# A change to a kernel

A Trainium2 kernel in raw Bass. Each change is traced through the code before it is run; then its result is given, and at the end why.

## The inputs

From the reference program:

~~~python
kernel_name = 'mk_gnn_resnorm_d4_gnn_r64_9af2a5'
~~~

The reference program's inputs, by name, type and shape:

~~~text
x: float32 [10000, 512]
src: int32 [2500]
dst: int32 [2500]
edge_attr_20: float32 [2500, 20]
edge_attr_4: float32 [2500, 4]
edge_attr_64: float32 [2500, 64]
edge_weight: float32 [2500]
L0_gnn_W1: float32 [1088, 512]
L0_gnn_b1: float32 [512]
L0_gnn_W2: float32 [512, 512]
L0_gnn_b2: float32 [512]
L0_gnn_W3: float32 [1024, 512]
L0_gnn_b3: float32 [512]
L0_gnn_W4: float32 [512, 512]
L0_gnn_b4: float32 [512]
L0_gnn_gamma: float32 [512]
L0_gnn_beta: float32 [512]
L1_gnn_W_l: float32 [512, 512]
L1_gnn_b_l: float32 [512]
L1_gnn_W_r: float32 [512, 512]
L1_gnn_gamma: float32 [512]
L1_gnn_beta: float32 [512]
L2_gnn_w_in2f_s: float32 [128, 32]
L2_gnn_w_in2f_v: float32 [128, 32]
L2_gnn_W1: float32 [20, 32]
L2_gnn_b1: float32 [32]
L2_gnn_W2: float32 [32, 192]
L2_gnn_b2: float32 [192]
L2_gnn_w_f2o1_s: float32 [64, 128]
L2_gnn_w_f2o1_v: float32 [64, 128]
L2_gnn_w_f2o2_s: float32 [128, 128]
L2_gnn_w_f2o2_v: float32 [128, 128]
L3_gnn_W: float32 [512, 1536]
~~~

## The kernel

This version passes the check below. Parts that the changes do not touch are left out, as marked.

~~~python
from contextlib import ExitStack, contextmanager
import numpy as np
import concourse.bass as bass
from concourse import mybir
F32 = mybir.dt.float32
I32 = mybir.dt.int32
ALU = mybir.AluOpType
ACT = mybir.ActivationFunctionType
AX_X = mybir.AxisListType.X
P = 128
N = 10000
D = 512
KB = D // P
E = 2500
EDGE_TILES = -(-E // P)
# ... lines 16 to 18 left out
NODE_TILES = ROWS // P
LAST_VALID_TILE = N // P
GROUP = 4
GROUPS = EDGE_TILES // GROUP
# ... lines 23 to 25 left out
HEADS = 8
HD = D // HEADS
ATT = D + HEADS
LN_EPS = 1e-5
PLAIN_BUFS = 0
PAIRS = NODE_TILES // 2
STATE = ATT + HEADS
# ... lines 33 to 40 left out
def message_phase(nc, k):
    with phase(nc, "m_") as (sb, ps, sem), ExitStack() as ctx:
# ... lines 43 to 90 left out
        slots = []
        for it in range(GROUPS + 2):
            slots += [(0, it, q) for q in range(GROUP) if it < GROUPS]
            slots += [(1, it - 1, q) for q in range(GROUP) if it >= 1]
        chunk = {}
        for layer, g, q in slots:
            if g < GROUPS:
                chunk[layer, g, q] = len(chunk)
        CHUNKS = len(chunk)
        STEPS = CHUNKS // GROUPS
# ... lines 101 to 104 left out
        def _(sp):
# ... lines 106 to 134 left out
        def _(pool):
# ... lines 136 to 164 left out
            for layer, g, q in slots:
# ... lines 166 to 176 left out
        def _(pe):
# ... lines 178 to 212 left out
            for layer, g, q in slots:
                if g < GROUPS:
# ... lines 215 to 236 left out
                    if c % STEPS == 1:
                        filter_hidden(c // STEPS)
                    if c % STEPS == 5:
                        filter_output(c // STEPS)
# ... lines 241 to 256 left out
        def _(act):
# ... lines 258 to 303 left out
            for layer, g, q in slots:
# ... lines 305 to 325 left out
                if g < GROUPS and chunk[layer, g, q] % STEPS == 2:
                    filter_logarithms(chunk[layer, g, q] // STEPS)
            sum_out(EDGE_TILES - 1)
        @block.vector
        def _(dve):
            order = [slot for slot in slots if slot in chunk]
# ... lines 332 to 411 left out
            for layer, g, q in slots:
                if g < GROUPS:
# ... lines 414 to 428 left out
                    for _ in range(COUNTS[c % STEPS]):
                        count(counts)
                        counts += 1
                    if c % STEPS == 2:
                        filter_positive(c // STEPS)
                    if c % STEPS == 3:
                        filter_softplus(c // STEPS)
                    if c % STEPS >= 6:
                        first = GROUP * (c // STEPS) + 2 * (c % STEPS - 6)
# ... lines 438 to 466 left out
def dense_phase(nc, k):
    k.state = nc.dram_tensor("state", [ROWS, STATE], F32).ap()
    k.aw_rows = nc.dram_tensor("aw_rows", [EDGE_TILES, P * HEADS], F32).ap()
    with phase(nc, "d_") as (sb, ps, sem), ExitStack() as ctx:
# ... lines 471 to 511 left out
        def _(sp):
# ... lines 513 to 541 left out
        def _(pe):
# ... lines 543 to 585 left out
        def _(act):
# ... lines 587 to 638 left out
        def _(dve):
# ... lines 640 to 698 left out
        def _(pool):
# ... lines 700 to 731 left out
def aggregate_phase(nc, k):
    with phase(nc, "a_") as (sb, ps, sem), ExitStack() as ctx:
# ... lines 734 to 749 left out
        def _(sp):
# ... lines 751 to 754 left out
        def _(pool):
# ... lines 756 to 778 left out
        def _(pe):
# ... lines 780 to 815 left out
        def _(act):
# ... lines 817 to 842 left out
        def _(dve):
# ... lines 844 to 858 left out
                correct(1, square[t % 2][:, :], k.minus_share[:, t:t + 1])
            for t in range(EDGE_TILES):
                dve.wait_ge(new_in[t % 4], 16 * (t // 4 + 1))
                correct(0, k.dst_rows_sb[:, t, :], k.share[:, t:t + 1])
                dve.wait_ge(new_sq, t + 1)
                correct(1, square[t % 2][:, :], k.share[:, t:t + 1])
            dve.wait_ge(summed, 1)
            dve.wait_ge(w_in, 64)
            n = [0]
            def step(ins):
                n[0] += 1
                ins.then_inc(fin, 1)
                dve.wait_ge(fin, n[0])
            step(nc.vector.tensor_scalar(mean[:, :], p_sum[:, :], 1.0 / N, None, ALU.mult))
            step(nc.vector.tensor_tensor(tmp[:, :], mean[:, :], mean[:, :], ALU.mult))
            step(nc.vector.scalar_tensor_tensor(out=var[:, :], in0=p_sq[:, :], scalar=1.0 / N, in1=tmp[:, :],
                                                op0=ALU.mult, op1=ALU.subtract))
            step(nc.vector.tensor_scalar(var[:, :], var[:, :], 0.0, LN_EPS, ALU.max, ALU.add))
            ident = k.ident[:, :].rearrange("p (a f) -> p a f", a=1).to_broadcast([P, KB, P])
            tmp3 = tmp[:, :].rearrange("p (c f) -> p c f", c=KB)
            step(nc.vector.tensor_tensor(tmp3, var[:, :].rearrange("p (c f) -> p c f", c=KB), ident, ALU.mult))
            step(nc.vector.tensor_reduce(compact[:, :], tmp3, AX_X, ALU.add))
            dve.wait_ge(power_done, 1)
            nc.vector.tensor_tensor(diag[:, :].rearrange("p (c f) -> p c f", c=KB), ident,
                                    power[:, :].rearrange("p (c a) -> p c a", a=1).to_broadcast([P, KB, P]),
                                    ALU.mult).then_inc(diag_done, 1)
            dve.wait_ge(power_spread, 1)
            step(nc.vector.tensor_tensor(k.bn_scale[:, :], p_T[0][:, :], gamma[:, :], ALU.mult))
            step(nc.vector.tensor_tensor(mean[:, :], mean[:, :], bl[:, :], ALU.add))
            step(nc.vector.tensor_tensor(mean[:, :], bl[:, :], mean[:, :], ALU.subtract))
            step(nc.vector.tensor_tensor(mean[:, :], mean[:, :], k.bn_scale[:, :], ALU.mult))
            step(nc.vector.tensor_tensor(k.bn_shift[:, :], mean[:, :], beta[:, :], ALU.add))
def tail_buffers(nc, k):
    k.tail = ExitStack()
    sb = lambda name, shape: k.tail.enter_context(nc.sbuf_tensor("pair_" + name, shape, F32, side="right"))
    sem = lambda name: k.tail.enter_context(nc.semaphore("pair_" + name))
    two = lambda name, shape: [sb(f"{name}{i}", shape) for i in range(2)]
    k.pair_p, k.pair_x1, k.pair_rows = (two(n, [P, 2, D]) for n in ("p", "x1", "rows"))
    k.pair_stats, k.pair_mv = two("stats", [P, 2, 6]), two("mv", [P, 2, 2])
    k.pair_neg, k.pair_rstd, k.pair_shift = (two(n, [P, 2]) for n in ("neg", "rstd", "shift"))
    k.eps = sb("eps", [P, 2])
    k.eps_set = sem("eps_set")
    k.pair_p_in, k.pair_x1_in, k.pair_gone = (
        [sem(f"{n}{i}") for i in range(2)] for n in ("p_in", "x1_in", "gone"))
    k.pair_scaled, k.pair_shifted, k.pair_leaky, k.pair_y, k.pair_st, k.pair_moments, k.pair_ready, k.pair_sc, k.pair_out = (
        sem(n) for n in ("scaled", "shifted", "leaky", "y", "st", "moments", "ready", "sc", "out"))
def norm_factors(norms):
    return (1.0, LN_EPS) if norms == 1 else (1.0 + LN_EPS + LN_EPS ** 2, LN_EPS ** 3)
def set_eps(nc, k, pool):
    nc.gpsimd.memset(k.eps[:, 0:1], norm_factors(1)[1]).then_inc(k.eps_set, 1)
    nc.gpsimd.memset(k.eps[:, 1:2], norm_factors(3)[1]).then_inc(k.eps_set, 1)
def reciprocal_deviation(nc, k, act, var, neg_mean, rstd, shift, done, base, norms=1):
    n = var.shape[-1]
    col = 0 if norms == 1 else 1
    nc.scalar.activation(rstd, var, ACT.Ln, bias=k.eps[:, col:col + 1], scale=norm_factors(norms)[0]).then_inc(done, 1)
    act.wait_ge(done, base + 1)
    nc.scalar.activation(rstd, rstd, ACT.Exp, scale=-0.5).then_inc(done, 1)
    act.wait_ge(done, base + 2)
    for i in range(n):
# ... lines 918 to 924 stand in the diff
    b, rows = j % 2, slice(j * 2 * P, (j + 1) * 2 * P)
    if j >= 2:
        sp.wait_ge(k.pair_y, j - 1)
    sp.dma_start(k.pair_p[b][:, :, :], k.p[rows, :].rearrange("(p a) d -> p a d", a=2)).then_inc(k.pair_p_in[b], 16)
    sp.dma_start(k.pair_x1[b][:, :, :], k.x1[rows, :].rearrange("(p a) d -> p a d", a=2)).then_inc(k.pair_x1_in[b], 16)
def pair_store(nc, k, sp, j):
    b, rows = j % 2, slice(j * 2 * P, (j + 1) * 2 * P)
    sp.wait_ge(k.pair_out, 2 * (j + 1))
    sp.dma_start(k.out[rows, :].rearrange("(p a) d -> p a d", a=2), k.pair_rows[b][:, :, :]).then_inc(k.pair_gone[b], 16)
def pair_leaky(nc, k, dve, j):
    b = j % 2
    a = k.pair_p[b][:, :, :]
    wide = lambda row: row[:, :].rearrange("p (a d) -> p a d", a=1).to_broadcast([P, 2, D])
    dve.wait_ge(k.pair_p_in[b], 16 * (j // 2 + 1))
    nc.vector.tensor_tensor(a, a, wide(k.bn_scale), ALU.mult).then_inc(k.pair_scaled, 1)
    dve.wait_ge(k.pair_scaled, j + 1)
    nc.vector.tensor_tensor(a, a, wide(k.bn_shift), ALU.add).then_inc(k.pair_shifted, 1)
    dve.wait_ge(k.pair_shifted, j + 1)
    nc.vector.scalar_tensor_tensor(out=a, in0=a, scalar=0.01, in1=a, op0=ALU.mult, op1=ALU.max
                                   ).then_inc(k.pair_leaky, 1)
def pair_moments(nc, k, dve, j):
    b = j % 2
    dve.wait_ge(k.pair_leaky, j + 1)
    dve.wait_ge(k.pair_x1_in[b], 16 * (j // 2 + 1))
    if j >= 2:
        dve.wait_ge(k.pair_gone[b], 16 * (j // 2))
    nc.vector.scalar_tensor_tensor(out=k.pair_rows[b][:, :, :], in0=k.pair_x1[b][:, :, :], scalar=2.0,
                                   in1=k.pair_p[b][:, :, :], op0=ALU.mult, op1=ALU.add).then_inc(k.pair_y, 1)
    dve.wait_ge(k.pair_y, j + 1)
    for s in range(2):
        nc.vector.bn_stats(k.pair_stats[b][:, s, :], k.pair_rows[b][:, s, :]).then_inc(k.pair_st, 1)
    for s in range(2):
        dve.wait_ge(k.pair_st, 2 * j + s + 1)
        nc.vector.bn_aggr(k.pair_mv[b][:, s, :], k.pair_stats[b][:, s, :]).then_inc(k.pair_moments, 1)
    dve.wait_ge(k.pair_moments, 2 * j + 2)
    nc.vector.tensor_scalar(k.pair_neg[b][:, :], k.pair_mv[b][:, :, 0], -1.0, None, ALU.mult).then_inc(k.pair_ready, 1)
def pair_normalise(nc, k, act, j):
    b = j % 2
    act.wait_ge(k.pair_ready, j + 1)
    reciprocal_deviation(nc, k, act, k.pair_mv[b][:, :, 1], k.pair_neg[b], k.pair_rstd[b][:, :], k.pair_shift[b],
                         k.pair_sc, 4 * j, norms=3)
    for s in range(2):
        row = k.pair_rows[b][:, s, :]
        nc.scalar.activation(row, row, ACT.Identity, bias=k.pair_shift[b][:, s:s + 1],
                             scale=k.pair_rstd[b][:, s:s + 1]).then_inc(k.pair_out, 1)
def edge_rows_phase(nc, k):
    tail_buffers(nc, k)
    with phase(nc, "e_") as (sb, ps, sem), ExitStack() as ctx:
        T = EDGE_TILES
        ws, wv = sb("ws", [P, F]), sb("wv", [P, F])
        other = [sb(f"other{i}", [P, D]) for i in range(4)]
        a, y = ([sb(f"{n}{i}", [P, 2, D]) for i in range(2)] for n in ("a", "y"))
        featT = [sb(f"featT{i}", [P, D]) for i in range(2)]
        stats, mv = ([sb(f"{n}{i}", [P, 2, w]) for i in range(2)] for n, w in (("stats", 6), ("mv", 2)))
        neg, rstd, shift = ([sb(f"{n}{i}", [P, 2]) for i in range(2)] for n in ("neg", "rstd", "shift"))
        edge, part, tile_sum = ([sb(f"{n}{i}", [P, w]) for i in range(2)]
                                for n, w in (("edge", 8 * F), ("part", 3 * F), ("tile_sum", 8 * F)))
        p_T, p_F, p_S = ([ps(f"p_{n}{i}", [P, D]) for i in range(2)] for n in "TFS")
        w_in = sem("w_in")
# ... lines 984 to 994 left out
        def _(sp):
# ... lines 996 to 998 left out
        def _(pool):
# ... lines 1000 to 1025 left out
        def _(dve):
# ... lines 1027 to 1085 left out
        def _(act):
# ... lines 1087 to 1089 left out
                reciprocal_deviation(nc, k, act, mv[b][:, :, 1], neg[b], rstd[b][:, :], shift[b], sc, 4 * t)
                for s in range(2):
                    nc.scalar.activation(rows_of(2 * t + s), y[b][:, s, :], ACT.Identity, bias=shift[b][:, s:s + 1],
                                         scale=rstd[b][:, s:s + 1]).then_inc(x2_done, 1)
            def turn_out(t):
                act.wait_ge(turned, t + 1)
                if t >= 2:
                    act.wait_ge(feat, t - 1)
                nc.scalar.activation(featT[t % 2][:, :], p_T[t % 2][:, :], ACT.Copy).then_inc(turned_out, 1)
            def sum_out(t):
                act.wait_ge(s_done, t + 1)
                if t >= 2:
                    act.wait_ge(scattered, 16 * (t - 1))
                nc.scalar.activation(tile_sum[t % 2][:, :], p_S[t % 2][:, 0:8 * F], ACT.Copy).then_inc(s_out, 1)
            nc.scalar.preload_act_table_set(ACT_SET)
            act.wait_ge(k.eps_set, 2)
            for t in range(T + 1):
                if t < T:
                    x2_rows(t)
                    turn_out(t)
                if t:
                    sum_out(t - 1)
        @block.tensor
        def _(pe):
            def turn(t):
                pe.wait_ge(x2_done, 2 * t + 1)
                if t >= 2:
                    pe.wait_ge(turned_out, t - 1)
                x2 = k.dst_rows_sb[:, t, :]
                vector = x2[:, B:].rearrange("p (b c) -> p c b", c=3)
                for c in range(4):
                    last = nc.tensor.transpose(p_T[t % 2][:, c * P:(c + 1) * P],
                                               x2[:, 0:B] if c == 0 else vector[:, c - 1, :], k.ident[:, :])
                last.then_inc(turned, 1)
            def features(t):
                pe.wait_ge(turned_out, t + 1)
                if t >= 2:
                    pe.wait_ge(edge_done, t - 1)
                for c in range(4):
                    last = nc.tensor.matmul(p_F[t % 2][:, c * F:(c + 1) * F], featT[t % 2][:, c * P:(c + 1) * P],
                                            (ws if c == 0 else wv)[:, :], start=True, stop=True)
                last.then_inc(feat, 1)
            def tile_sums(t):
                pe.wait_ge(s_part, t + 1)
                pe.wait_ge(v_part, t + 1)
                pe.wait_ge(edge_done, t + 1)
                if t >= 2:
                    pe.wait_ge(s_out, t - 1)
                nc.tensor.matmul(p_S[t % 2][:, 0:8 * F], k.same_src[:, t, :], edge[t % 2][:, :], start=True, stop=True
                                 ).then_inc(s_done, 1)
            pe.wait_ge(w_in, 32)
            for u in range(T + 1):
                if u < T:
                    turn(u)
                    features(u)
                if u:
                    tile_sums(u - 1)
def equivariant_phase(nc, k):
    pass
def scores_phase(nc, k):
# ... lines 1150 to 1156 stand in the diff
        outT = [sb(f"outT{i}", [P, 2, D]) for i in range(2)]
        logs, pos = (sb(n, [P, 2, B]) for n in ("logs", "pos"))
        y = [sb(f"y{i}", [P, 2, D]) for i in range(2)]
# ... lines 1160 to 1166 stand in the diff
            "p (h e) -> p h e", h=HEADS)
        away = sb("away", [P, P])
        less, both = sb("less", [P, HEADS]), sb("both", [P, HEADS, HD + 1])
        old = [sb(f"old{i}", [P, STATE + HEADS]) for i in range(2)]
        new, part = sb("new", [P, STATE]), sb("part", [P, HEADS, HD + 1])
        fall, factor = sb("fall", [P, 2, HEADS]), sb("factor", [P, 2, HEADS])
        p_T = [ps(f"p_T{i}", [P, D]) for i in range(2)]
        p_O, p_R, p_qv, p_k = (ps("p_" + n, [P, D]) for n in ("O", "R", "qv", "k"))
        p_S = ps("p_S", [P, 2, D])
        w_in, w2_scaled = sem("w_in"), sem("w2_scaled")
        sums_in = [sem(f"sums_in{i}") for i in range(AHEAD)]
        turned, turned_out, first_done, first_out, logs_done, pos_done, ssp_done, second_done, y_done = (
            sem(n) for n in ("turned", "turned_out", "first", "first_out", "logs", "pos", "ssp", "second", "y"))
        st, mv_done, ready, sc, x3_done = (sem(n) for n in ("st", "mv", "ready", "sc", "x3"))
        q_done, q_out, k_done, prod_done, aw_done, aw_out, spread_in, away_done, cand_done, top_done, less_done = (
            sem(n) for n in ("q_done", "q_out", "k_done", "prod", "aw", "aw_out", "spread_in", "away", "cand", "top",
                             "less"))
        weighed, v_done, vw_done, s_done, old_in, new_top, fall_done, factors, scaled, part_done, merged, gone = (
            sem(n) for n in ("weighed", "v_done", "vw", "s_done", "old_in", "new_top", "fall", "factors", "scaled",
                             "part", "merged", "gone"))
        HERE = plain_plan(STEPS)
        def rows_of(t, s):
            return (k.src_rows_sb, k.dst_rows_sb)[s][:, t, :]
        def state_parts(buf):
            return buf[:, 0:ATT].rearrange("p (h f) -> p h f", h=HEADS)
        def turn_number(step, place):
            before = 0
            for i in range(step):
                before += 2 * (0 <= i - 2 < T) + 2 * (i < T)
            if place >= 2:
                return before + 2 * (0 <= step - 2 < T) + place - 2
            return before + place
        block = ctx.enter_context(nc.Block())
        @block.sync
        def _(sp):
            for out, w in ((w1s, k.L2_o1s), (w1v, k.L2_o1v), (w2s, k.L2_o2s), (w2v, k.L2_o2v)):
                sp.dma_start(out[:, :], w).then_inc(w_in, 16)
            pair_load(nc, k, sp, 0)
            pair_load(nc, k, sp, 1)
            sp.dma_start(k.wqk, k.L3_W[:, 0:2 * D].rearrange("(c p) n -> p c n", p=P)).then_inc(k.wqk_in, 16)
# ... lines 1207 to 1227 stand in the diff
            for b in range(2):
                sp.wait_ge(k.pair_gone[b], 16 * (PAIRS // 2))
        @block.gpsimd
        def _(pool):
            def gather_sums(u):
                if u >= AHEAD:
                    n = turn_number((u - AHEAD) // 2, 2 + u % 2)
                    pool.wait_ge(turned, n + 1)
                pool.indirect_dma_start(sums[u % AHEAD][:, :], None, k.sum2[:, :],
                                        at_rows(k.index[:, u % 2, u // 2:u // 2 + 1])).then_inc(sums_in[u % AHEAD], 16)
            def gather_state(t):
                if t:
                    pool.wait_ge(gone, 16 * t)
                pool.indirect_dma_start(old[t % 2][:, 0:STATE], None, k.state[:, :],
                                        at_rows(k.index[:, 0, t:t + 1])).then_inc(old_in, 16)
            def scatter_state(t):
                pool.wait_ge(merged, t + 1)
                pool.indirect_dma_start(k.state[:, :], at_rows(k.unique[:, 0, t:t + 1]), new[:, :], None
                                        ).then_inc(gone, 16)
            for u in range(AHEAD):
                gather_sums(u)
            gather_state(0)
            for step in range(STEPS):
                for u in (2 * step + AHEAD, 2 * step + AHEAD + 1):
                    if u < 2 * T:
                        gather_sums(u)
                t = step - 4
                if 0 <= t < T:
                    scatter_state(t)
                    if t + 1 < T:
                        gather_state(t + 1)
            pool.wait_ge(gone, 16 * T)
        @block.tensor
        def _(pe):
            def turn_sums(t, s):
                u, n = 2 * t + s, turn_number(t, 2 + s)
                pe.wait_ge(sums_in[u % AHEAD], 16 * (u // AHEAD + 1))
                if n >= 2:
                    pe.wait_ge(turned_out, n - 1)
                for c in range(4):
                    last = nc.tensor.transpose(p_T[n % 2][0:2 * F, c * P:(c + 1) * P],
                                               sums[u % AHEAD][:, c * 2 * F:(c + 1) * 2 * F], k.ident[:, :])
                last.then_inc(turned, 1)
            def turn_x3(t, s):
                n = turn_number(t + 2, s)
                pe.wait_ge(x3_done, 2 * t + s + 1)
                if n >= 2:
                    pe.wait_ge(turned_out, n - 1)
                for c in range(KB):
                    last = nc.tensor.transpose(p_T[n % 2][:, c * P:(c + 1) * P],
                                               rows_of(t, s)[:, c * P:(c + 1) * P], k.ident[:, :])
                last.then_inc(turned, 1)
            def first(t, s):
                u = 2 * t + s
                pe.wait_ge(turned_out, turn_number(t, 2 + s) + 1)
                if u:
                    pe.wait_ge(first_out, u)
                nc.tensor.matmul(p_O[:, 0:P], w1s[:, :], sumT[s][:, 0, :], start=True, stop=True)
                nc.tensor.matmul(p_O[:, P:D], w1v[:, :], sumT[s][:, 1:4, :].rearrange("k c n -> k (c n)"),
# ... lines 1287 to 1321 left out
            def tile_sums(t):
# ... lines 1323 to 1326 left out
                for half in range(2):
                    hs = slice(half * HEADS // 2, (half + 1) * HEADS // 2)
                    last = nc.tensor.matmul(p_S[:, half, 0:ATT // 2].rearrange("p (h f) -> p h f", h=HEADS // 2),
# ... lines 1330 to 1332 left out
            for step in range(STEPS):
# ... lines 1334 to 1359 left out
        def _(act):
# ... lines 1361 to 1363 left out
                if u >= 2:
                    act.wait_ge(first_done, u - 1)
                nc.scalar.activation(sumT[s][:, :, :], p_T[n % 2][0:2 * F, :].rearrange("k (c n) -> k c n", c=4),
                                     ACT.Copy).then_inc(turned_out, 1)
            def x3_turned_out(t, s):
                n = turn_number(t + 2, s)
                act.wait_ge(turned, n + 1)
                if s == 0 and t:
                    act.wait_ge(q_done, t)
                if s == 1 and t >= 2:
                    act.wait_ge(v_done, t - 1)
                out = (srcT if s == 0 else dstT[t % 2])
                nc.scalar.activation(out, p_T[n % 2][:, :].rearrange("p (c n) -> p c n", c=KB), ACT.Copy
                                     ).then_inc(turned_out, 1)
            def first_product_out(t, s):
                act.wait_ge(first_done, 2 * t + s + 1)
                if t >= 2:
                    act.wait_ge(second_done, 2 * t - 2)
                nc.scalar.activation(outT[t % 2][:, s, :], p_O[:, :], ACT.Copy, scale=(2 * F) ** -0.5
                                     ).then_inc(first_out, 1)
            def logarithms(t):
                act.wait_ge(first_out, 2 * t + 2)
                if t:
                    act.wait_ge(ssp_done, t)
                nc.scalar.activation(logs[:, :, :], outT[t % 2][:, :, 0:B], ACT.Abs).then_inc(logs_done, 1)
                act.wait_ge(logs_done, 3 * t + 1)
                nc.scalar.activation(logs[:, :, :], logs[:, :, :], ACT.Exp, scale=-1.0).then_inc(logs_done, 1)
                act.wait_ge(logs_done, 3 * t + 2)
                nc.scalar.activation(logs[:, :, :], logs[:, :, :], ACT.Ln, bias=1.0).then_inc(logs_done, 1)
            def second_product_out(t, s):
                act.wait_ge(second_done, 2 * t + s + 1)
                if t >= 2:
                    act.wait_ge(x3_done, 2 * t - 2)
                nc.scalar.activation(y[t % 2][:, s, :], p_R[:, :], ACT.Copy).then_inc(y_done, 1)
            def x3_rows(t):
                b = t % 2
                act.wait_ge(ready, t + 1)
                reciprocal_deviation(nc, k, act, mv[b][:, :, 1], neg[b], rstd[b][:, :], shift[b], sc, 4 * t)
                for s in range(2):
                    nc.scalar.activation(rows_of(t, s), y[b][:, s, :], ACT.Identity, bias=shift[b][:, s:s + 1],
                                         scale=rstd[b][:, s:s + 1]).then_inc(x3_done, 1)
            def query_out(t):
                act.wait_ge(q_done, t + 1)
                if t:
                    act.wait_ge(prod_done, t)
                nc.scalar.activation(q[:, :], p_qv[:, :], ACT.Copy, scale=float(HD) ** -0.5).then_inc(q_out, 1)
            def away_from(t):
                if t:
                    act.wait_ge(cand_done, t)
                same = k.same_src[:, t, :] if t < T - 1 else k.same_src_last[:, :]
                nc.scalar.activation(away[:, :], same, ACT.Copy, bias=-BIG, scale=BIG).then_inc(away_done, 1)
            def weights(t):
                act.wait_ge(less_done, t + 1)
                if t:
                    act.wait_ge(s_done, t)
                nc.scalar.activation(both[:, :, HD], less[:, :], ACT.Exp).then_inc(weighed, 1)
            def state_factors(t):
                act.wait_ge(fall_done, t + 1)
                if t:
                    act.wait_ge(part_done, t)
# ... lines 1424 to 1457 stand in the diff
        def _(dve):
            def softplus(t):
                dve.wait_ge(logs_done, 3 * t + 3)
                if t:
                    dve.wait_ge(ssp_done, t)
                half = outT[t % 2][:, :, 0:B]
                nc.vector.tensor_scalar(pos[:, :, :], half, 0.0, None, ALU.max).then_inc(pos_done, 1)
                dve.wait_ge(pos_done, t + 1)
                nc.vector.scalar_tensor_tensor(out=half, in0=logs[:, :, :], scalar=-LOG2, in1=pos[:, :, :],
                                               op0=ALU.add, op1=ALU.add).then_inc(ssp_done, 1)
            def moments(t, s):
                b = t % 2
                dve.wait_ge(y_done, 2 * t + s + 1)
                nc.vector.bn_stats(stats[b][:, s, :], y[b][:, s, :]).then_inc(st, 1)
                dve.wait_ge(st, 2 * t + s + 1)
                if t >= 2:
                    dve.wait_ge(sc, 4 * t - 4)
                nc.vector.bn_aggr(mv[b][:, s, :], stats[b][:, s, :]).then_inc(mv_done, 1)
                if s:
                    dve.wait_ge(mv_done, 2 * t + 2)
                    nc.vector.tensor_scalar(neg[b][:, :], mv[b][:, :, 0], -1.0, None, ALU.mult).then_inc(ready, 1)
            def scores(t):
                dve.wait_ge(k_done, t + 1)
                dve.wait_ge(q_out, t + 1)
                if t:
                    dve.wait_ge(aw_done, t)
                nc.vector.tensor_tensor(prod[:, :], p_k[:, :], q[:, :], ALU.mult).then_inc(prod_done, 1)
                dve.wait_ge(prod_done, t + 1)
                nc.vector.tensor_reduce(k.scores[:, t, :], prod[:, :].rearrange("p (h f) -> p h f", h=HEADS), AX_X,
                                        ALU.add).then_inc(aw_done, 1)
            def tile_maximum(t):
                top = old[t % 2][:, STATE:STATE + HEADS]
                dve.wait_ge(spread_in, 16 * (t + 1))
# ... lines 1491 to 1497 stand in the diff
                if t >= 2:
                    dve.wait_ge(fall_done, t - 1)
                nc.vector.tensor_reduce(top, cand[:, :, :], AX_X, ALU.max).then_inc(top_done, 1)
                dve.wait_ge(top_done, t + 1)
                if t:
                    dve.wait_ge(weighed, t)
                nc.vector.tensor_tensor(less[:, :], k.scores[:, t, :], top, ALU.subtract).then_inc(less_done, 1)
            def weigh_values(t):
                dve.wait_ge(v_done, t + 1)
                dve.wait_ge(weighed, t + 1)
                if t:
                    dve.wait_ge(s_done, t)
                nc.vector.tensor_tensor(both[:, :, 0:HD], p_qv[:, :].rearrange("p (h f) -> p h f", h=HEADS),
                                        both[:, :, HD:HD + 1].to_broadcast([P, HEADS, HD]), ALU.mult
                                        ).then_inc(vw_done, 1)
            def new_maximum(t):
                buf, top = old[t % 2], new[:, ATT:STATE]
                dve.wait_ge(old_in, 16 * (t + 1))
                dve.wait_ge(top_done, t + 1)
                nc.vector.tensor_tensor(top, buf[:, ATT:STATE], buf[:, STATE:STATE + HEADS], ALU.max
                                        ).then_inc(new_top, 1)
                dve.wait_ge(new_top, t + 1)
                if t:
                    dve.wait_ge(factors, t)
                nc.vector.tensor_tensor(fall[:, :, :], buf[:, ATT:STATE + HEADS].rearrange("p (a h) -> p a h", a=2),
                                        top.rearrange("p (a h) -> p a h", a=1).to_broadcast([P, 2, HEADS]),
                                        ALU.subtract).then_inc(fall_done, 1)
            def merge(t):
                wide = lambda i: factor[:, i, :].rearrange("p (h a) -> p h a", a=1).to_broadcast([P, HEADS, HD + 1])
                dve.wait_ge(factors, t + 1)
                dve.wait_ge(s_done, t + 1)
                nc.vector.tensor_tensor(state_parts(new), state_parts(old[t % 2]), wide(0), ALU.mult
                                        ).then_inc(scaled, 1)
                if t:
                    dve.wait_ge(merged, t)
                nc.vector.tensor_tensor(
                    part[:, :, :].rearrange("p (a h) f -> p a h f", a=2),
                    p_S[:, :, 0:ATT // 2].rearrange("p a (h f) -> p a h f", h=HEADS // 2),
                    wide(1).rearrange("p (a h) f -> p a h f", a=2), ALU.mult).then_inc(part_done, 1)
                dve.wait_ge(scaled, t + 1)
                dve.wait_ge(part_done, t + 1)
                nc.vector.tensor_tensor(state_parts(new), state_parts(new), part[:, :, :], ALU.add).then_inc(merged, 1)
            dve.wait_ge(w_in, 64)
            nc.vector.tensor_scalar(w2s[:, :], w2s[:, :], float(B) ** -0.5, None, ALU.mult).then_inc(w2_scaled, 1)
            nc.vector.tensor_scalar(w2v[:, :], w2v[:, :], float(B) ** -0.5, None, ALU.mult).then_inc(w2_scaled, 1)
            pair = 0
            for step in range(STEPS):
                a, b, c, d, e = step, step - 1, step - 2, step - 3, step - 4
                if 0 <= d < T:
                    scores(d)
                if 0 <= e < T:
# ... lines 1549 to 1576 stand in the diff
        G, BUFS = T // 2, 3
        sums = [sb(f"sums{i}", [P, 2, STATE]) for i in range(BUFS)]
        inv = [sb(f"inv{i}", [P, 2, HEADS]) for i in range(2)]
        y, out = ([sb(f"{n}{i}", [P, 2, D]) for i in range(2)] for n in ("y", "out"))
        stats, mv = ([sb(f"{n}{i}", [P, 2, w]) for i in range(2)] for n, w in (("stats", 6), ("mv", 2)))
        neg, rstd, shift = ([sb(f"{n}{i}", [P, 2]) for i in range(2)] for n in ("neg", "rstd", "shift"))
        sums_in = [sem(f"sums_in{i}") for i in range(BUFS)]
        inv_done, att, y_done, st, mv_done, ready, sc, out_done, gone = (
            sem(n) for n in ("inv", "att", "y", "st", "mv", "ready", "sc", "out", "gone"))
        block = ctx.enter_context(nc.Block())
        @block.gpsimd
        def _(pool):
            def gather(g):
                if g >= BUFS:
                    pool.wait_ge(att, 2 * (g - BUFS + 1))
                for s in range(2):
                    pool.indirect_dma_start(sums[g % BUFS][:, s, :], None, k.state[:, :],
                                            at_rows(k.index[:, 0, 2 * g + s:2 * g + s + 1])
                                            ).then_inc(sums_in[g % BUFS], 16)
            def scatter(g):
                for s in range(2):
                    t = 2 * g + s
                    pool.wait_ge(out_done, t + 1)
                    if t:
                        pool.wait_ge(gone, 16 * t)
                    pool.indirect_dma_start(k.out[:, :], at_rows(k.unique[:, 0, t:t + 1]), out[g % 2][:, s, :], None
                                            ).then_inc(gone, 16)
            for g in range(BUFS):
                gather(g)
            for g in range(G):
                scatter(g)
                if g + BUFS < G:
                    gather(g + BUFS)
            pool.wait_ge(gone, 16 * T)
        @block.vector
        def _(dve):
            for g in range(G):
                b, c = g % 2, g % BUFS
                heads = [sums[c][:, s, 0:ATT].rearrange("p (h f) -> p h f", h=HEADS) for s in range(2)]
                dve.wait_ge(sums_in[c], 32 * (g // BUFS + 1))
                if g >= 2:
                    dve.wait_ge(att, 2 * g - 2)
                for s in range(2):
                    nc.vector.reciprocal(inv[b][:, s, :], heads[s][:, :, HD]).then_inc(inv_done, 1)
                dve.wait_ge(inv_done, 2 * g + 2)
                if g >= 2:
                    dve.wait_ge(out_done, 2 * g - 2)
                for s in range(2):
                    nc.vector.tensor_tensor(
                        y[b][:, s, :].rearrange("p (h f) -> p h f", h=HEADS), heads[s][:, :, 0:HD],
                        inv[b][:, s, :].rearrange("p (h a) -> p h a", a=1).to_broadcast([P, HEADS, HD]), ALU.mult
                        ).then_inc(att, 1)
                dve.wait_ge(att, 2 * g + 2)
                nc.vector.tensor_tensor(y[b][:, :, :], y[b][:, :, :], k.src_rows_sb[:, 2 * g:2 * g + 2, :], ALU.add
                                        ).then_inc(y_done, 1)
                dve.wait_ge(y_done, g + 1)
                for s in range(2):
                    nc.vector.bn_stats(stats[b][:, s, :], y[b][:, s, :]).then_inc(st, 1)
                for s in range(2):
                    dve.wait_ge(st, 2 * g + s + 1)
# ... lines 1637 to 1640 left out
        def _(act):
# ... lines 1642 to 1651 left out
TABLES = [("sum0", D), ("x1", D), ("p", D), ("sum2", 8 * F), ("sum3", ATT), ("max3", HEADS)]
# ... lines 1653 to 1657 left out
def build(nc, args, out, debug=None):
# ... lines 1659 to 1699 left out
    with ExitStack() as ctx:
        ctx.enter_context(nc.allow_non_contiguous_dma(reason="bias columns and strided weights"))
# ... lines 1702 to 1719 left out
        k.scores = sb("scores", [P, EDGE_TILES, HEADS])
# ... lines 1721 to 1768 left out
~~~

## The check

Each version is built for the chip and then run in the instruction-level simulator with its race detector on. The run must end, and the outputs must be finite and agree with the reference within bounds. A version can fail by a data race, a semaphore race, a deadlock, NaN or inf, wrong values, a read of memory that it has not written, or a refusal by the build. The simulator fills memory that was never written with NaN and refuses most reads of bytes that still belong to an earlier tile.

## Change 1, to the kernel above

~~~diff
--- before.py
+++ after.py
@@ -918,7 +918,7 @@
         nc.scalar.activation(shift[:, i:i + 1], neg_mean[:, i:i + 1], ACT.Copy, scale=rstd[:, i:i + 1]).then_inc(done, 1)
     act.wait_ge(done, base + 2 + n)
 def plain_plan(steps):
-    plan = [3, 2, 2] + [1 + i % 2 for i in range(steps - 3)]
+    plan = [3, 3, 2, 2] + [2 - i % 2 for i in range(steps - 4)]
     assert sum(plan) == PAIRS
     return plan
 def pair_load(nc, k, sp, j):
@@ -1150,7 +1150,7 @@
     pass
 def values_phase(nc, k):
     with phase(nc, "f_") as (sb, ps, sem), ExitStack() as ctx:
-        T, AHEAD, STEPS = EDGE_TILES, 6, EDGE_TILES + 5
+        T, AHEAD, STEPS = EDGE_TILES, 6, EDGE_TILES + 4
         w1s, w1v, w2s, w2v = sb("w1s", [2 * F, B]), sb("w1v", [2 * F, B]), sb("w2s", [B, B]), sb("w2v", [B, B])
         sums = [sb(f"sums{i}", [P, 8 * F]) for i in range(AHEAD)]
         sumT = [sb(f"sumT{i}", [2 * F, 4, P]) for i in range(2)]
@@ -1160,7 +1160,7 @@
         stats, mv = ([sb(f"{n}{i}", [P, 2, w]) for i in range(2)] for n, w in (("stats", 6), ("mv", 2)))
         neg, rstd, shift = ([sb(f"{n}{i}", [P, 2]) for i in range(2)] for n in ("neg", "rstd", "shift"))
         slots = lambda first, n: k.same_dst[:, first:first + n, :].rearrange("p t e -> p (t e)")
-        spread, prod, q = slots(0, 8).rearrange("p (e h) -> p e h", h=HEADS), slots(8, KB), slots(12, KB)
+        spread, prod, q = slots(0, 8).rearrange("p (h e) -> p h e", h=HEADS), slots(8, KB), slots(12, KB)
         srcT = k.same_dst[:, 16:20, :]
         dstT = [k.column_acc[:, i, :].rearrange("p (c e) -> p c e", c=KB) for i in range(2)]
         cand = k.filters[:, :, :, :].rearrange("p t c f -> p (t c f)")[:, KB * 2 * D:KB * 2 * D + HEADS * P].rearrange(
@@ -1207,21 +1207,28 @@
             sp.dma_start(k.wv[:, :, :], k.L3_W[:, 2 * D:3 * D].rearrange("(c p) n -> p c n", p=P)).then_inc(k.wqk_in, 16)
             pair = 0
             for step in range(STEPS):
+                here = HERE[step - 1] if step else 0
+                if here > 2:
+                    for j in range(pair, pair + here):
+                        pair_load(nc, k, sp, j + 2)
+                        pair_store(nc, k, sp, j)
                 t = step - 3
                 if 0 <= t < T:
                     sp.wait_ge(aw_done, t + 1)
-                    sp.dma_start(k.aw_rows[t, :].rearrange("(p h) -> p h", h=HEADS), k.scores[:, t, :]
+                    sp.dma_start(k.aw_rows[t, :].rearrange("(h p) -> p h", h=HEADS), k.scores[:, t, :]
                                  ).then_inc(aw_out, 16)
                     sp.wait_ge(aw_out, 16 * (t + 1))
                     if t:
                         sp.wait_ge(cand_done, t)
-                    sp.dma_start(spread[:, :, :].rearrange("p e h -> p (e h)"),
+                    sp.dma_start(spread[:, :, :].rearrange("p h e -> p (h e)"),
                                  k.aw_rows[t:t + 1, :].to_broadcast([P, P * HEADS])).then_inc(spread_in, 16)
-                for _ in range(HERE[step - 1] if step else 0):
-                    if pair + 2 < PAIRS:
-                        pair_load(nc, k, sp, pair + 2)
-                    pair_store(nc, k, sp, pair)
-                    pair += 1
+                if here <= 2:
+                    for j in range(pair, pair + here):
+                        if j + 2 < PAIRS:
+                            pair_load(nc, k, sp, j + 2)
+                    for j in range(pair, pair + here):
+                        pair_store(nc, k, sp, j)
+                pair += here
             while pair < PAIRS:
                 pair_store(nc, k, sp, pair)
                 pair += 1
@@ -1424,34 +1431,38 @@
                 nc.scalar.activation(factor[:, :, :], fall[:, :, :], ACT.Exp).then_inc(factors, 1)
             nc.scalar.preload_act_table_set(ACT_SET)
             pair = 0
-            for step in range(STEPS):
+            for step in range(STEPS + 1):
                 a, b, c, d, e = step, step - 1, step - 2, step - 3, step - 4
+                late = HERE[step - 1] if step else 0
+                if 0 <= d < T:
+                    away_from(d)
                 if 0 <= b < T:
                     second_product_out(b, 0)
                 if 0 <= c < T:
                     x3_turned_out(c, 0)
                     x3_turned_out(c, 1)
+                if 0 <= e < T:
+                    state_factors(e)
                 if 0 <= b < T:
                     second_product_out(b, 1)
                 if a < T:
                     sums_turned_out(a, 0)
-                if 0 <= e < T:
-                    state_factors(e)
-                if 0 <= d < T:
-                    away_from(d)
+                for _ in range(max(late - 1, min(late, 1))):
+                    pair_normalise(nc, k, act, pair)
+                    pair += 1
                 if 0 <= c < T:
                     query_out(c)
                 if a < T:
                     first_product_out(a, 0)
                     sums_turned_out(a, 1)
+                if 0 <= d < T:
+                    weights(d)
                 if 0 <= b < T:
                     x3_rows(b)
-                if 0 <= d < T:
-                    weights(d)
                 if a < T:
                     first_product_out(a, 1)
                     logarithms(a)
-                for _ in range(HERE[step]):
+                if late > 1:
                     pair_normalise(nc, k, act, pair)
                     pair += 1
         @block.vector
@@ -1491,7 +1502,7 @@
                 dve.wait_ge(away_done, t + 1)
                 if t:
                     dve.wait_ge(top_done, t)
-                nc.vector.tensor_tensor(cand[:, :, :], spread[:, :, :].rearrange("p e h -> p h e"),
+                nc.vector.tensor_tensor(cand[:, :, :], spread[:, :, :],
                                         away[:, :].rearrange("p (a e) -> p a e", a=1).to_broadcast([P, HEADS, P]),
                                         ALU.add).then_inc(cand_done, 1)
                 dve.wait_ge(cand_done, t + 1)
@@ -1549,28 +1560,24 @@
                     new_maximum(e)
                 if 0 <= b < T:
                     moments(b, 0)
-                    moments(b, 1)
                 if 0 <= e < T:
                     merge(e)
-                extra = HERE[step]
-                if extra:
-                    pair_leaky(nc, k, dve, pair)
-                    if extra == 1:
-                        pair_moments(nc, k, dve, pair)
-                        pair += 1
+                if 0 <= b < T:
+                    moments(b, 1)
                 if 0 <= d < T:
                     tile_maximum(d)
-                if extra > 1:
-                    pair_moments(nc, k, dve, pair)
-                    pair += 1
+                if HERE[step]:
+                    pair_leaky(nc, k, dve, pair)
                 if 0 <= d < T:
                     weigh_values(d)
+                if HERE[step]:
+                    pair_moments(nc, k, dve, pair)
                 if a < T:
                     softplus(a)
-                for _ in range(extra - 1):
-                    pair_leaky(nc, k, dve, pair)
-                    pair_moments(nc, k, dve, pair)
-                    pair += 1
+                for j in range(pair + 1, pair + HERE[step]):
+                    pair_leaky(nc, k, dve, j)
+                    pair_moments(nc, k, dve, j)
+                pair += HERE[step]
 def attended_rows_phase(nc, k):
     with phase(nc, "o_") as (sb, ps, sem), ExitStack() as ctx:
         T = EDGE_TILES
~~~

### Trace

1. The hunks in order.
- `plan` becomes `[3, 3, 2, 2] + [2 - i % 2 ...]`.
- `STEPS` in `values_phase` becomes `EDGE_TILES + 4`.
- `spread` (eight slots of `k.same_dst`) is viewed head-major.
- SP: groups of three go before the score DMAs, smaller groups load first and then store, and the `aw_rows` layout becomes `(h p)`.
- ACT: one extra trip, `late = HERE[step - 1]`; `away_from`, `state_factors` and `weights` move earlier, and `pair_normalise` is split.
- DVE: `cand` reads `spread` directly, `merge(e)` goes between the two `moments`, and the pair calls move.

2. Counts. T = ceil(2500/128) = 20. The old plan over 25 steps gives 7 + 22 + 11 = 40, and the old assert passed, so PAIRS is 40. The new plan over 24 steps gives 10 + 20 entries of 2,1,2,1..., which is 10 + 30 = 40. The assert holds.

3. Does any stage lose a trip? The deepest printed stage is `e = step - 4`, which reaches 19 at step 23. The pool's `t = step - 4` does the same, so `scatter_state(19)` is issued and `pool.wait_ge(gone, 16 * T)` gets 320. On ACT, step 24 has a=24, b=23, c=22, d=21, e=20, all outside their guards, so only `late = HERE[23] = 1` runs. ACT normalises all 40 pairs. SP's loop handles the sum of HERE[0..22] = 39, and `while pair < PAIRS` stores pair 39. Loads cover 2..39: at step 23 the group is 37, 38, and only load 39 passes the guard. Each `pair_gone[b]` reaches 320.

4. Layout of the scores. `"(h p) -> p h"` places scores[p,h] at h*128+p of the 1024-element row. The broadcast read fills `spread` flat, so `spread[q,h,e]` = scores[e,h]. Adding `away` broadcast over h gives the same `cand[q,h,e]` as the old transposed view, and the maximum over X still runs over e. The DRAM write now has a strided last dimension. `allow_non_contiguous_dma` is entered in `build`, and 1024 one-element runs are far below the 65,535 per engine that the Trainium skill on DMA engines gives. The read waits for `aw_out` 16*(t+1), the full count. Overwriting `spread` waits for `cand_done` t. The other printed use of `spread` is that add, and both its SBUF inputs start at partition 0. Closed.

5. Startup with two groups of three: can it stall? DVE step 0 does pairs 0, 1, 2. Pair 2 needs load 2 and store 0. SP step 1 issues load 2 at `pair_y >= 1`, then store 0 at `pair_out >= 2`. ACT step 1 normalises pairs 0 and 1 after `second_product_out(0,·)` and `sums_turned_out(1,0)`. The second product needs `softplus(0)`, issued on DVE before pairs 1 and 2. Pair 2 then proceeds. SP goes on with store 1 and load 4, which waits for `pair_y >= 3`. Then comes store 2, after ACT's end-of-step normalise. That one comes after `x3_rows(0)`, which needs DVE step 1's moments, and DVE has reached step 1 by then.

6. DVE step 1 does pairs 3, 4, 5. Pair 3 needs store 1, pair 4 needs store 2. Pair 5 needs load 5, which SP step 2 issues at `pair_y >= 4`, and store 3, which needs ACT step 2's middle group (pairs 3, 4). Before that ACT needs `x3_turned_out(0,·)`, fed by `x3_rows(0)`, and `second_product_out(1,·)`, fed by `softplus(1)`, issued on DVE before pairs 4 and 5. No cycle. DVE step 2 does pairs 6 and 7: stores 4 and 5 follow ACT step 2's middle and end normalises, and `softplus(2)` precedes pair 7.

7. A middle trip, a group of two following a group of two, first pair p. SP step s issues the spread, then load p (`pair_y >= p-1`) and load p+1 (`pair_y >= p`), both reached by DVE step s-1. It then stores p-2 and p-1. Does loading both before storing lock? Pair p-1's y needs store p-3, which belongs to an earlier SP step. No lock. DVE's `pair_moments(p)` needs store p-2, normalised mid-step on ACT. Pair p+1 needs store p-1, normalised at ACT's end, after `logarithms(a)`. DVE issues p+1 after `softplus(a)`, and the ACT tail waits for nothing DVE does later. After a group of one, the needed stores are older still. SP reaches step s+1 without blocking DVE step s.

8. Buffers of the pairs. A load overwrites p and x1 after `pair_y` counts their last reader. `pair_rows` and `pair_mv` for pair j are rewritten behind `pair_gone` of pair j-2, which follows both `pair_out` increments and hence ACT's reads. With the two load semaphores per parity, only one load per semaphore is in flight, since load j+2 follows pair j's waits on both. Closed by those waits.

9. `away_from(d)` now leads the trip. It waits for `cand_done` d, incremented by `tile_maximum(d-1)`. ACT already waited for the later `less_done` of that tile in `weights(d-1)`. It closes at once.

10. `state_factors(e)` before `second_product_out(b,1)`. It waits for `fall_done` e+1 and `part_done` e. The latter is last trip's merge. The former needs DVE's `scores(d)` and `new_maximum(e)`, the first calls of the trip. `scores(d)` needs `q_out` d+1, from ACT's previous trip, and `k_done` d+1. PE's place for that product is in left-out lines. The tile's transposes left ACT at step s-1, so it can run then. `merge(e)` waits for `factors`, now produced earlier, and for `s_done`, whose inputs `weighed` and `vw_done` belong to trip s-1. Nothing printed makes PE's work of trip s wait for `moments(b,1)`: the transposes of x3(b) are numbered in step b+2 = s+1.

11. `weights(d)` before `x3_rows(b)`. It waits for `less_done` d+1. DVE gets there through `moments(b,1)`, whose `y_done` comes from `second_product_out(b,1)`, ahead on ACT. The spread for d comes from SP step s, behind only step s-1's stores, all normalised in ACT step s-1. `both` is protected by `s_done` d, already met through `merge`. `x3_rows(b)` then has `ready`. No cycle. DVE's `pair_leaky` before `weigh_values` needs only a load.

12. Overwrites around the moved calls: `mv` and `neg` keep `sc >= 4t-4`, which covers both reads of tile t-2. `new` keeps `old_in`, behind `gone`. `factor` keeps `part_done`, `fall` keeps `factors`, and `top` in `old[t % 2]` keeps `fall_done` t-1. The moves remove no wait.

13. Weighing: the counts are exact, the layout is consistent at writer and reader, and the printed waits admit an order through startup, middle and end. The riskiest new access is pair 5's rewrite of `pair_rows[1]`, closed by `dve.wait_ge(k.pair_gone[b], 16 * (j // 2))` together with SP's interleaved load and store. The remaining risk is the hidden PE order against the earlier `state_factors`. The forecast is that the version passes.

Verdict before the run: it passes the check (chance of passing: 87 in 100).

### Result

The version passed the check. It also gave the right result on a Trainium2 chip.

## Why change 1 passed

A near version deadlocked:

~~~text
DeadlockException: Deadlock detected!
simulate(): machine quiescent with 12 timeline(s) still parked — deadlock:
  Core 0: DVE waits for SP, SP waits for ACT, ACT waits for DVE.
  The program has branches, so an instruction said to be still to come may never run.
  Core 0: DVE is stuck at I-11012 (EventSemaphore, just before kernel.py:1505): f_spread_in (Sem159) is 0 and must be >= 16. SP I-7402 (DMACopy, kernel.py:1223) would add 16, but comes 2 instructions after I-7398, where SP is stuck; 19 more instructions would add to it.
[cut]
~~~

From that version to this one:

~~~diff
--- before.py
+++ after.py
@@ -919,5 +919,5 @@
     act.wait_ge(done, base + 2 + n)
 def plain_plan(steps):
-    plan = [3, 3, 3, 2] + [2 - i % 2 for i in range(steps - 6)] + [1, 1]
+    plan = [3, 3, 2, 2] + [2 - i % 2 for i in range(steps - 4)]
     assert sum(plan) == PAIRS
     return plan
~~~

The easiest place to break is SP's trip at step 3. It is the first with `t = step - 3` at 0, so the first spread DMA is issued there. A group with `here > 2` puts its stores ahead of that DMA. ACT runs the last normalise of a group of three (`if late > 1`) after `weights(d)`, which waits for `less_done`, and DVE reaches `less_done` only past `spread_in`.

The line that keeps it right is `plan = [3, 3, 2, 2] + ...`. The threes are handled by SP at steps 1 and 2, where no score DMA exists. At step 3 `HERE[2]` is 2, so the spread DMA precedes the stores of pairs 6 and 7.

The near version has `HERE[2]` = 3. Its step 3 must store pairs 6, 7 and 8 first, and `pair_store` of pair 8 waits for `pair_out >= 18`. ACT normalises 6 and 7, then stands in `weights(0)`. The message shows DVE at `f_spread_in` 0, needing 16, and the ring DVE, SP, ACT. Its kept part does not name SP's wait; store 8 is likely, being two DMAs before the spread DMA if waits ride on their DMAs. The rule comes from the code (in-order waits), and the message confirms the ring.

The trace in hindsight. The forecast was right. Step 11 decided it: the spread for a tile is "behind only step s-1's stores, all normalised in ACT step s-1". That holds for this plan, but the step leaves its premise unsaid: no group of three may reach SP once `t >= 0`. Steps 5 and 6 cover the threes at steps 1 and 2 only for stalls among the pairs, and step 13 names pair 5's buffer as the riskiest place instead. Step 10 rested partly on PE's left-out order; the pass settles that doubt for this version.

To carry over. When a schedule table decides whether stores go before or after a DMA that another engine awaits, run by hand the first trip in which that DMA exists, and check that every store ahead of it is fed by work its engine does before waiting on that DMA's consumer.
